# A change to a kernel

A Trainium2 kernel in Tile for eight cores. Each change is traced through the code before it is run; then its result is given, and at the end why.

## The inputs

From the reference program:

~~~python
kernel_name = 'mk_macaron_d1_jaxref_r4_912a2f'
_drawn_inputs = setup_float32
def setup_float32(seed: int=0):
    np.random.seed(seed)
    _w = jnp.asarray
    def _L0_attn_setup():
        import jax, jax.numpy as jnp
        import numpy as np
        D_MODEL = 256
        B, S = (4, 512)
        key = jax.random.key(0)
        k1, k2, k3 = jax.random.split(key, 3)
        scale = 1.0 / np.sqrt(D_MODEL)
        x = jax.random.normal(k1, (B, S, D_MODEL), dtype=jnp.float32)
        Wq = jax.random.normal(k2, (D_MODEL, D_MODEL), dtype=jnp.float32) * scale
        bq = jnp.zeros((D_MODEL,), dtype=jnp.float32)
        Wk = jax.random.normal(k3, (D_MODEL, D_MODEL), dtype=jnp.float32) * scale
        bk = jnp.zeros((D_MODEL,), dtype=jnp.float32)
        return {'x': x, 'Wq': Wq, 'bq': bq, 'Wk': Wk, 'bk': bk}
    _L0_attn_in = _L0_attn_setup()
    def _L0_ffn_setup():
        import jax, jax.numpy as jnp
        import numpy as np
        BLOCK = 16
        _GRID = jnp.array([0.0, 0.5, 1.0, 1.5, 2.0, 3.0, 4.0, 6.0], dtype=jnp.float32)
        _MID = jnp.array([0.25, 0.75, 1.25, 1.75, 2.5, 3.5, 5.0], dtype=jnp.float32)
        def fp4_quant_dequant(x):
            shape = x.shape
            xb = x.reshape(shape[:-1] + (shape[-1] // BLOCK, BLOCK))
            scale = jnp.max(jnp.abs(xb), axis=-1, keepdims=True) / 6.0
            scale = jnp.maximum(scale, jnp.float32(1e-12))
            xn = xb / scale
            idx = jnp.searchsorted(_MID, jnp.abs(xn))
            q = _GRID[idx] * jnp.sign(xn) * scale
            return q.reshape(shape)
        def fp4_linear(x, w):
            xq = fp4_quant_dequant(x)
            wq = fp4_quant_dequant(w)
            return jnp.einsum('bsk,nk->bsn', xq, wq)
        key = jax.random.key(0)
        k1, k2, k3, k4 = jax.random.split(key, 4)
        H, I = (256, 704)
        x = jax.random.normal(k1, (4, 1024, H), dtype=jnp.float32)
        w_gate = jax.random.normal(k2, (I, H), dtype=jnp.float32) * 0.02
        w_up = jax.random.normal(k3, (I, H), dtype=jnp.float32) * 0.02
        w_down = jax.random.normal(k4, (H, I), dtype=jnp.float32) * 0.02
        return {'x': x, 'w_gate': w_gate, 'w_up': w_up, 'w_down': w_down}
    _L0_ffn_in = _L0_ffn_setup()
    _d = {'L0_attn_x': _L0_attn_in['x'], 'L0_attn_Wq': _L0_attn_in['Wq'], 'L0_attn_bq': _L0_attn_in['bq'], 'L0_attn_Wk': _L0_attn_in['Wk'], 'L0_attn_bk': _L0_attn_in['bk'], 'L0_ffn_w_gate': _L0_ffn_in['w_gate'], 'L0_ffn_w_up': _L0_ffn_in['w_up'], 'L0_ffn_w_down': _L0_ffn_in['w_down']}
    _x0 = _d['L0_attn_x']
    _d['L0_attn_x'] = jax.random.normal(jax.random.fold_in(jax.random.key(0), 1), (32, 512, 256), dtype=_x0.dtype)
    del _x0
    return _d
def setup_float32(seed=0):
    import zlib
    import numpy as np
    out = dict(_drawn_inputs(seed))
    spreads = {'L0_attn_bq': (0.0, 0.8), 'L0_attn_bk': (0.0, 0.8)}
    factors = {'L0_ffn_w_gate': 2.695}
    for name, (base, spread) in spreads.items():
        noise = np.random.default_rng([zlib.crc32(name.encode()), seed]).standard_normal(out[name].shape)
        drawn = base * np.exp(spread * noise) if base else spread * noise
        out[name] = jnp.asarray(drawn.astype(out[name].dtype))
    for name, factor in factors.items():
        out[name] = (out[name] * factor).astype(out[name].dtype)
    return out
def setup_inputs():
    return {k: jnp.asarray(v).astype(jnp.bfloat16) for k, v in setup_float32(0).items()}
~~~

## The kernel

This version passes the check below. Lines that stand in the diff are not repeated here, as marked.

~~~python
import concourse.bass as bass
from concourse import mybir
from concourse.masks import make_identity
dt = mybir.dt
ALU = mybir.AluOpType
AF = mybir.ActivationFunctionType
AX = mybir.AxisListType
PSUM = bass.MemoryType.PSUM
BF = dt.bfloat16
F32 = dt.float32
D = 256
FF = 704
NB = 4
NT = 4
S = 512
P14 = float(2.0 ** 14)
RND = float(1.5 * 2.0 ** 32)
EPS = 1e-5
FLOOR = 1e-12
def input_shard_spec():
# ... lines 21 to 28 stand in the diff
    nc = tc.nc
    x, out = ins["L0_attn_x"], outs[0]
    groups = [list(range(8))]
    from contextlib import ExitStack
# ... lines 33 to 50 stand in the diff
        wqk = const.tile([128, 2, 2, D], BF, name="wqk")
        bq = const.tile([128, 2, 1], BF, name="bq")
        nc.sync.dma_start(out=wqk[:, 0], in_=ins["L0_attn_Wq"].rearrange("(c p) d -> p c d", p=128))
        nc.scalar.dma_start(out=wqk[:, 1], in_=ins["L0_attn_Wk"].rearrange("(c p) d -> p c d", p=128))
        nc.sync.dma_start(out=bq[:], in_=ins["L0_attn_bq"].rearrange("(c p o) -> p c o", p=128, o=1))
        ident = const.tile([128, 128], BF, name="ident")
# ... lines 57 to 65 stand in the diff
            sc = wprep.tile([n_part, nblk], F32, name=f"wsc{nblk}")
            nc.vector.tensor_scalar(out=sc[:], in0=mx[:], scalar1=1.0 / 6.0, scalar2=FLOOR,
                                    op0=ALU.mult, op1=ALU.max)
# ... lines 69 to 75 stand in the diff
            nc.vector.tensor_tensor(out=b3(y[:]), in0=b3(src), in1=bc(inv[:]), op=ALU.mult)
# ... lines 77 to 300 stand in the diff
                f1.C(p)
# ... lines 302 to 317 stand in the diff
        outv = out.rearrange("(r b) (p i) d -> b p r (i d)", r=8, i=NT)
        with tc.tile_pool(name="gu2", bufs=2, space=PSUM, reuse_waits="tile") as f2.gup:
            with tc.collective(replica_groups=groups, shared_outs=[r[:] for r in recv], sems=NB) as cc:
                f2.B(0)
                after(f2.silus[0], at.exps[-1])
                for p in range(8):
                    if p + 1 < 8:
                        f2.B(p + 1)
                    f2.C(p)
                    f2.Dn(p)
                    if p == 0:
                        f2.X(3)
                    if p % 2 == 1:
                        b = p // 2
                        inc = cc.remote_dma_broadcast_einops(recv[b][:], ob[b][:].rearrange("p i d -> p (i d)"),
                                                             remote_sem=cc.sems[b], repeat="R p f -> S p R f")
                for b in range(NB):
                    cc.wait_inc(cc.sems[b], inc, acquire=[recv[b][:]])
                    nc.sync.dma_start(out=outv[b], in_=recv[b][:])
~~~

## The check

Each version is built for the chip and then run in the instruction-level simulator with its race detector on. The run must end, and the outputs must be finite and agree with the reference within bounds. A version can fail by a data race, a semaphore race, a deadlock, NaN or inf, wrong values, a read of memory that it has not written, or a refusal by the build. The simulator fills memory that was never written with NaN and refuses most reads of bytes that still belong to an earlier tile. Tile gives a tile its slot at its first write; tiles of one tag take their slots in the order in which the code first writes them, while other ready work may be reordered; a deadlock over slots is found when the kernel is built.

## Change 1, to the kernel above

~~~diff
--- before.py
+++ after.py
@@ -21,8 +21,8 @@
     c8 = ("core_a", "core_b", "hbm")
     return {
         "L0_attn_x": (c8, None, None),
-        "L0_ffn_w_gate": (c8, None),
-        "L0_ffn_w_up": (c8, None),
+        "L0_ffn_w_gate": (("core_b", "hbm"), "core_a"),
+        "L0_ffn_w_up": (("core_b", "hbm"), "core_a"),
         "L0_ffn_w_down": ("hbm", ("core_a", "core_b")),
     }
 def kernel(tc, ins, outs):
@@ -33,18 +33,20 @@
     with ExitStack() as ctx:
         const = ctx.enter_context(tc.tile_pool(name="const", bufs=1))
         big = ctx.enter_context(tc.tile_pool(name="big", bufs=1))
-        work = ctx.enter_context(tc.tile_pool(name="work", bufs=3))
-        wprep = ctx.enter_context(tc.tile_pool(name="wprep", bufs=1))
+        work = ctx.enter_context(tc.tile_pool(name="work", bufs=2))
+        work3 = ctx.enter_context(tc.tile_pool(name="work3", bufs=3))
         small = ctx.enter_context(tc.tile_pool(name="small", bufs=6))
+        stat = ctx.enter_context(tc.tile_pool(name="stat", bufs=1))
         pst = ctx.enter_context(tc.tile_pool(name="pst", bufs=1, space=PSUM))
-        wgu_raw = const.tile([88, 2, D], BF, name="wgu_raw")
+        wgu_raw = const.tile([88, 2, 2, 128], BF, name="wgu_raw")
         wd_raw = const.tile([128, 176], BF, name="wd_raw")
         xin = [big.tile([128, NT, D], BF, name=f"xin{b}") for b in range(NB)]
-        nc.sync.dma_start(out=wgu_raw[:, 0, :], in_=ins["L0_ffn_w_gate"][:, :])
-        nc.scalar.dma_start(out=wgu_raw[:, 1, :], in_=ins["L0_ffn_w_up"][:, :])
-        wdv = ins["L0_ffn_w_down"].rearrange("(c b j) k -> c j b k", c=2, b=4)
-        for c in range(2):
-            nc.sync.dma_start(out=wd_raw[c * 64:(c + 1) * 64, :], in_=wdv[c])
+        for t in range(2):
+            for gu, nm in enumerate(("L0_ffn_w_gate", "L0_ffn_w_up")):
+                eng = nc.sync if gu == 0 else nc.scalar
+                eng.dma_start(out=wgu_raw[:, gu, t, :],
+                              in_=ins[nm].rearrange("(b t j) k -> t j b k", t=2, j=8)[t])
+        nc.sync.dma_start(out=wd_raw[:], in_=ins["L0_ffn_w_down"].rearrange("(b j) k -> j b k", j=16))
         for b in range(NB):
             eng = nc.scalar if b % 2 == 0 else nc.sync
             eng.dma_start(out=xin[b][:], in_=x[b].rearrange("(p i) d -> p i d", i=NT))
@@ -57,9 +59,12 @@
         make_identity(nc, ident[:])
         mhalf = const.tile([128, NT], F32, name="mhalf")
         nc.gpsimd.memset(mhalf[:], -0.5)
+        wdp = const.tile([128, 2, 64 + FF], BF, name="wdp")
+        nc.gpsimd.memset(wdp[:, :, 0:64], 0.0)
         mine = const.tile([128, 528], BF, name="mine")
         every = const.tile([128, 8, 528], BF, name="every")
-        def quant_weight(src, n_part, nblk, dst, post, perm):
+        def quant_weight(src, n_part, G, NBK, dst, post):
+            nblk = G * NBK
             mx = wprep.tile([n_part, nblk], F32, name=f"wmx{nblk}")
             nc.vector.tensor_reduce(out=mx[:], in_=src.rearrange("p (b j) -> p b j", j=16), axis=AX.X,
                                     op=ALU.max, apply_absolute_value=True)
@@ -69,7 +74,7 @@
             inv = wprep.tile([n_part, nblk], F32, name=f"winv{nblk}")
             nc.vector.reciprocal(out=inv[:], in_=sc[:])
             nc.vector.tensor_scalar(out=inv[:], in0=inv[:], scalar1=1.0 / P14, scalar2=None, op0=ALU.mult)
-            nc.vector.tensor_scalar(out=sc[:], in0=sc[:], scalar1=P14 * post, scalar2=None, op0=ALU.mult)
+            nc.gpsimd.tensor_scalar(out=sc[:], in0=sc[:], scalar1=P14 * post, scalar2=None, op0=ALU.mult)
             y = wprep.tile([n_part, nblk * 16], dt.float16, name=f"wy{nblk}")
             b3 = lambda t: t.rearrange("p (b j) -> p b j", j=16)
             bc = lambda t: t.unsqueeze(2).to_broadcast([n_part, nblk, 16])
@@ -77,224 +82,288 @@
             u = y[:].bitcast(dt.uint16)
             nc.vector.tensor_scalar(out=u, in0=u, scalar1=255.0, scalar2=None, op0=ALU.add)
             nc.vector.tensor_scalar(out=u, in0=u, scalar1=0xFE00, scalar2=None, op0=ALU.bitwise_and)
-            if perm:
-                dst_v = dst.rearrange("p (c j b) -> p c b j", j=16, b=4)
-                src_v = y[:].rearrange("p (c b j) -> p c b j", j=16, b=4)
-                sc_v = sc[:].rearrange("p (c b) -> p c b", b=4).unsqueeze(3).to_broadcast([n_part, nblk // 4, 4, 16])
-            else:
-                dst_v, src_v, sc_v = b3(dst), b3(y[:]), bc(sc[:])
-            nc.vector.tensor_tensor(out=dst_v, in0=src_v, in1=sc_v, op=ALU.mult)
+            nc.vector.tensor_tensor(
+                out=dst.rearrange("p (g j b) -> p g b j", j=16, b=NBK),
+                in0=y[:].rearrange("p (g b j) -> p g b j", j=16, b=NBK),
+                in1=sc[:].rearrange("p (g b) -> p g b", b=NBK).unsqueeze(3).to_broadcast([n_part, G, NBK, 16]),
+                op=ALU.mult)
         wq_gu = const.tile([88, 512], BF, name="wq_gu")
-        quant_weight(wgu_raw[:].rearrange("p g d -> p (g d)"), 88, 32, wq_gu[:], 1.0, True)
-        quant_weight(wd_raw[:], 128, 11, mine[:, 352:528], 0.5, False)
-        psw = pst.tile([128, 4, 88], BF, name="psw", tag="tr")
-        for kk in range(2):
-            for gu in range(2):
-                blk = wq_gu[:, gu * D + kk * 128: gu * D + (kk + 1) * 128]
-                nc.tensor.transpose(psw[:, kk * 2 + gu, :], blk, ident[:88, :88])
-        nc.vector.tensor_copy(out=mine[:, 0:352], in_=psw[:].rearrange("p a r -> p (a r)"))
+        with tc.tile_pool(name="wprep", bufs=1) as wprep, tc.high_priority():
+            quant_weight(wgu_raw[:].rearrange("p g t d -> p (g t d)"), 88, 4, 8, wq_gu[:], 1.0)
+            quant_weight(wd_raw[:], 128, 1, 11, mine[:, 352:528], 0.5)
+            psw = pst.tile([128, 4, 88], BF, name="psw", tag="tr")
+            for a in range(4):
+                nc.tensor.transpose(psw[:, a, :], wq_gu[:, a * 128:(a + 1) * 128], ident[:88, :88])
+            nc.scalar.copy(out=mine[:, 0:352], in_=psw[:].rearrange("p a r -> p (a r)"))
         with tc.collective(replica_groups=groups, shared_outs=[every[:]], sems=1) as cc:
             inc = cc.remote_dma_broadcast_einops(every[:], mine[:], remote_sem=cc.sems[0], repeat="R p f -> S p R f")
             cc.wait_inc(cc.sems[0], inc, acquire=[every[:]])
-        W = const.tile([128, 2, 2 * FF], BF, name="W")
-        for kk in range(2):
-            for gu in range(2):
-                a = kk * 2 + gu
-                nc.vector.tensor_copy(out=W[:, kk, gu * FF:(gu + 1) * FF].rearrange("p (r c) -> p r c", r=8),
-                                      in_=every[:, :, a * 88:(a + 1) * 88])
-        wdn = const.tile([128, 2, FF], BF, name="wdn")
-        for h in range(2):
-            nc.vector.tensor_copy(out=wdn[:, h].rearrange("p (c k) -> p c k", c=4),
-                                  in_=every[:, :, 352:528].rearrange("p (c h) k -> p h c k", h=2)[:, h])
-        wdp = const.tile([128, 2, FF], BF, name="wdp")
-        nc.gpsimd.tensor_copy(out=wdp[:].rearrange("p h (c j b) -> p (h c) b j", j=16, b=4),
-                              in_=wdn[:].rearrange("p h (c b j) -> p (h c) b j", j=16, b=4))
-        WD = const.tile([128, 6, D], BF, name="WD")
-        for half in range(2):
-            psd = pst.tile([128, 3, D], BF, name="psd", tag="tr")
-            for q in range(3):
-                kc = half * 3 + q
-                w = 128 if kc < 5 else 64
-                for h in range(2):
-                    nc.tensor.transpose(psd[:w, q, h * 128:(h + 1) * 128], wdp[:, h, kc * 128: kc * 128 + w], ident[:])
-            if half == 0:
-                nc.scalar.copy(out=WD[:, 0:3], in_=psd[:])
-            else:
-                nc.scalar.copy(out=WD[:, 3:5], in_=psd[:, 0:2])
-                nc.scalar.copy(out=WD[:64, 5], in_=psd[:64, 2])
-        wqkp = const.tile([128, 2, 2, D], BF, name="wqkp")
-        nc.gpsimd.tensor_copy(out=wqkp[:].rearrange("p w e (c j b) -> p (w e c) b j", j=16, b=4),
-                              in_=wqk[:].rearrange("p w e (c b j) -> p (w e c) b j", j=16, b=4))
+        W = const.tile([128, 2, 2, FF], BF, name="W")
+        WDa = const.tile([128, 6, D], BF, name="WDa")
+        WDb = const.tile([128, 6, D], BF, name="WDb")
         A = const.tile([128, 2, D], BF, name="A")
         cvec = const.tile([128, 2], F32, name="cvec")
-        for m in range(2):
-            psa = pst.tile([128, 512], F32, name="psa", tag="dn")
-            for ec in range(2):
-                nc.tensor.matmul(psa[:, 0:D], lhsT=wqkp[:, 0, ec, m * 128:(m + 1) * 128], rhs=wqkp[:, 1, ec, :],
-                                 start=(ec == 0), stop=(ec == 1))
-            nc.scalar.mul(out=A[:, m], in_=psa[:, 0:D], mul=1.0 / 16.0)
-            psc = pst.tile([128, 512], F32, name="psc", tag="dn")
-            for ec in range(2):
-                nc.tensor.matmul(psc[:, 0:1], lhsT=wqkp[:, 1, ec, m * 128:(m + 1) * 128], rhs=bq[:, ec, :],
-                                 start=(ec == 0), stop=(ec == 1))
-            nc.scalar.mul(out=cvec[:, m:m + 1], in_=psc[:, 0:1], mul=1.0 / 16.0)
-        nat = lambda t: t.rearrange("p (c b j) -> p c j b", j=16, b=4)
-        prm = lambda t: t.rearrange("p (c j b) -> p c j b", j=16, b=4)
-        def layernorm(src, dst, natural):
-            mv = small.tile([128, NT, 2], F32, name="mv")
-            for i in range(NT):
-                st = small.tile([128, 6], F32, name="st")
-                nc.vector.bn_stats(out=st[:], in_=src[:, i])
-                nc.vector.bn_aggr(out=mv[:, i], in_=st[:])
+        wqkp = const.tile([128, 2, 2, D], BF, name="wqkp")
+        def build_W():
+            for gu in range(2):
+                for kk in range(2):
+                    nc.vector.tensor_copy(
+                        out=W[:, kk, gu].rearrange("p (j r b) -> p r j b", j=16, r=4),
+                        in_=every[:, 4 * kk:4 * kk + 4, gu * 176:(gu + 1) * 176].rearrange("p r (j b) -> p r j b", b=11))
+            for h in range(2):
+                nc.gpsimd.tensor_copy(
+                    out=wdp[:, h, 64:].rearrange("p (j r b) -> p r j b", j=16, r=4),
+                    in_=every[:, :, 352:528].rearrange("p (r h) (j b) -> p h r j b", h=2, b=11)[:, h])
+        def build_WD():
+            for dst, off in ((WDa, 64), (WDb, 0)):
+                for half in range(2):
+                    psd = pst.tile([128, 3, D], BF, name="psd", tag="tr")
+                    for q in range(3):
+                        lo = off + (half * 3 + q) * 128
+                        w = min(128, 64 + FF - lo)
+                        for h in range(2):
+                            nc.tensor.transpose(psd[:w, q, h * 128:(h + 1) * 128], wdp[:, h, lo:lo + w], ident[:])
+                    if w == 128:
+                        nc.scalar.copy(out=dst[:, half * 3:half * 3 + 3], in_=psd[:])
+                    else:
+                        nc.scalar.copy(out=dst[:, 3:5], in_=psd[:, 0:2])
+                        nc.scalar.copy(out=dst[:64, 5], in_=psd[:64, 2])
+        def build_A():
+            nc.gpsimd.tensor_copy(out=wqkp[:].rearrange("p w e (c j b) -> p (w e c) b j", j=16, b=8),
+                                  in_=wqk[:].rearrange("p w e (c b j) -> p (w e c) b j", j=16, b=8))
+            for m in range(2):
+                psa = pst.tile([128, 512], F32, name="psa", tag="dn")
+                for ec in range(2):
+                    nc.tensor.matmul(psa[:, 0:D], lhsT=wqkp[:, 0, ec, m * 128:(m + 1) * 128], rhs=wqkp[:, 1, ec, :],
+                                     start=(ec == 0), stop=(ec == 1))
+                nc.scalar.mul(out=A[:, m], in_=psa[:, 0:D], mul=1.0 / 16.0)
+                psc = pst.tile([128, 512], F32, name="psc", tag="dn")
+                for ec in range(2):
+                    nc.tensor.matmul(psc[:, 0:1], lhsT=wqkp[:, 1, ec, m * 128:(m + 1) * 128], rhs=bq[:, ec, :],
+                                     start=(ec == 0), stop=(ec == 1))
+                nc.scalar.mul(out=cvec[:, m:m + 1], in_=psc[:, 0:1], mul=1.0 / 16.0)
+        nat = lambda t: t.rearrange("p (c b j) -> p c j b", j=16, b=8)
+        prm = lambda t: t.rearrange("p (c j b) -> p c j b", j=16, b=8)
+        def rsqrt(ve):
             rstd = small.tile([128, NT], F32, name="rstd")
-            nc.gpsimd.tensor_scalar(out=rstd[:], in0=mv[:, :, 1], scalar1=EPS, scalar2=None, op0=ALU.add)
-            nc.gpsimd.tensor_tensor(out=rstd[:], in0=rstd[:], in1=mhalf[:], op=ALU.pow)
-            for i in range(NT):
-                i_ap, o_ap = src[:, i], dst[:, i]
-                if natural:
-                    i_ap, o_ap = nat(i_ap), prm(o_ap)
-                nc.vector.tensor_scalar(out=o_ap, in0=i_ap, scalar1=mv[:, i, 0:1], scalar2=rstd[:, i:i + 1],
-                                        op0=ALU.subtract, op1=ALU.mult)
-        def quant(src, G, dst, nm):
-            mx = small.tile([128, G, 4], F32, name=f"{nm}mx")
-            nc.vector.tensor_reduce(out=mx[:], in_=src.rearrange("p (g j b) -> p g b j", j=16, b=4), axis=AX.X,
+            nc.gpsimd.tensor_tensor(out=rstd[:], in0=ve[:], in1=mhalf[:], op=ALU.pow)
+            return rstd
+        def block_scale_views(G, NBK):
+            v = lambda t: t.rearrange("p (g j b) -> p g j b", j=16, b=NBK)
+            bc = lambda t: t.unsqueeze(2).to_broadcast([128, G, 16, NBK])
+            return v, bc
+        def blockmax(src, G, NBK, nm):
+            mx = small.tile([128, G, NBK], F32, name=f"{nm}mx")
+            nc.vector.tensor_reduce(out=mx[:], in_=src.rearrange("p (g j b) -> p g b j", j=16, b=NBK), axis=AX.X,
                                     op=ALU.max, apply_absolute_value=True)
-            sc = small.tile([128, G, 4], BF, name=f"{nm}sc")
-            nc.vector.tensor_scalar(out=sc[:], in0=mx[:], scalar1=P14 / 6.0, scalar2=P14 * FLOOR,
-                                    op0=ALU.mult, op1=ALU.max)
-            inv = small.tile([128, G, 4], BF, name=f"{nm}inv")
+            return mx
+        def quantize(src, sc, dsc, dst, G, NBK, nm, eng):
+            inv = small.tile([128, G, NBK], BF, name=f"{nm}inv")
             with nc.allow_low_precision(reason="bf16 block scales"):
                 nc.vector.reciprocal(out=inv[:], in_=sc[:])
-            y = work.tile([128, G * 64], dt.float16, name=f"{nm}y")
-            v = lambda t: t.rearrange("p (g j b) -> p g j b", j=16, b=4)
-            bc = lambda t: t.unsqueeze(2).to_broadcast([128, G, 16, 4])
+            v, bc = block_scale_views(G, NBK)
+            y = work.tile([128, G * NBK * 16], dt.float16, name=f"{nm}y")
             nc.vector.tensor_tensor(out=v(y[:]), in0=v(src), in1=bc(inv[:]), op=ALU.mult)
             u = y[:].bitcast(dt.uint16)
             nc.vector.tensor_scalar(out=u, in0=u, scalar1=RND, scalar2=-RND, op0=ALU.add, op1=ALU.add)
-            nc.vector.tensor_tensor(out=v(dst), in0=v(y[:]), in1=bc(sc[:]), op=ALU.mult)
-        def transposes(src, nm):
+            eng.tensor_tensor(out=v(dst), in0=v(y[:]), in1=bc(dsc[:]), op=ALU.mult)
+        def plain_scale(mx, G, NBK, nm):
+            sc = small.tile([128, G, NBK], BF, name=f"{nm}sc")
+            nc.vector.tensor_scalar(out=sc[:], in0=mx[:], scalar1=P14 / 6.0, scalar2=P14 * FLOOR,
+                                    op0=ALU.mult, op1=ALU.max)
+            return sc
+        def transposes(src, nm, eng):
             pt = pst.tile([128, 2, S], BF, name="pt", tag="tr")
             for i in range(NT):
                 for kk in range(2):
                     nc.tensor.transpose(pt[:, kk, i * 128:(i + 1) * 128], src[:, i, kk * 128:(kk + 1) * 128], ident[:])
             t = work.tile([128, 2, S], BF, name=nm)
-            nc.scalar.copy(out=t[:], in_=pt[:])
+            if eng is nc.scalar:
+                eng.copy(out=t[:], in_=pt[:])
+            else:
+                eng.tensor_copy(out=t[:], in_=pt[:])
             return t
+        flat = lambda t: t[:].rearrange("p i d -> p (i d)")
         class FFN:
-            def __init__(self, src, dst, natural, final):
-                self.src, self.dst, self.natural, self.final = src, dst, natural, final
+            def __init__(self):
                 self.xqT, self.h, self.hq = {}, {}, {}
                 self.silus = []
-            def X(self, b):
-                xn = work.tile([128, NT, D], BF, name="xn")
-                layernorm(self.src[b], xn, self.natural)
-                xq = work.tile([128, NT, D], BF, name="xq")
-                quant(xn[:].rearrange("p i d -> p (i d)"), 16, xq[:].rearrange("p i d -> p (i d)"), "x")
-                self.xqT[b] = transposes(xq, "xqT")
             def B(self, p):
                 b, pair = divmod(p, 2)
-                h = self.h[p] = work.tile([128, 2, FF], BF, name="h")
+                h = self.h[p] = work3.tile([128, 2, FF], BF, name="h")
                 for q in range(2):
                     i = pair * 2 + q
                     g = self.gup.tile([128, 1536], F32, name="g")
+                    Wf = W[:].rearrange("p k g f -> p k (g f)")
                     for kk in range(2):
                         for lo, hi in ((0, 512), (512, 1024), (1024, 1408)):
                             nc.tensor.matmul(g[:, lo:hi], lhsT=self.xqT[b][:, kk, i * 128:(i + 1) * 128],
-                                             rhs=W[:, kk, lo:hi], start=(kk == 0), stop=(kk == 1))
-                    sg = work.tile([128, FF], BF, name="sg")
+                                             rhs=Wf[:, kk, lo:hi], start=(kk == 0), stop=(kk == 1))
+                    sg = work3.tile([128, FF], BF, name="sg")
                     self.silus.append(nc.scalar.activation(out=sg[:], in_=g[:, 0:FF], func=AF.Silu))
-                    nc.vector.tensor_tensor(out=h[:, q].rearrange("p (c j b) -> p c b j", j=16, b=4),
-                                            in0=g[:, FF:2 * FF].rearrange("p (c b j) -> p c b j", j=16, b=4),
-                                            in1=sg[:].rearrange("p (c b j) -> p c b j", j=16, b=4), op=ALU.mult)
+                    nc.vector.tensor_tensor(out=h[:, q], in0=g[:, FF:2 * FF], in1=sg[:], op=ALU.mult)
             def C(self, p):
-                hq = self.hq[p] = work.tile([128, 2, FF], BF, name="hq")
-                quant(self.h[p][:].rearrange("p q f -> p (q f)"), 22, hq[:].rearrange("p q f -> p (q f)"), "h")
+                hq = self.hq[p] = work.tile([128, 2 * FF], BF, name="hq")
+                hf = self.h[p][:].rearrange("p q f -> p (q f)")
+                sc = plain_scale(blockmax(hf, 2, 44, "h"), 2, 44, "h")
+                quantize(hf, sc, sc, hq[:], 2, 44, "h", nc.vector if p == 7 else nc.gpsimd)
             def Dn(self, p):
                 b, pair = divmod(p, 2)
                 hq = self.hq[p]
                 dn = pst.tile([128, 2, D], F32, name="dn", tag="dn")
+                hT = work.tile([128, 11, 128], BF, name="hT")
+                for lo, hi in ((0, 6), (6, 11)):
+                    ht = pst.tile([128, 6, 128], BF, name="ht", tag="tr")
+                    for k in range(lo, hi):
+                        nc.tensor.transpose(ht[:, k - lo], hq[:, k * 128:(k + 1) * 128], ident[:])
+                    nc.scalar.copy(out=hT[:, lo:hi], in_=ht[:, 0:hi - lo])
                 for q in range(2):
-                    ht = pst.tile([128, 6, 128], BF, name="ht", tag="tr")
-                    for kc in range(6):
-                        w = 128 if kc < 5 else 64
-                        nc.tensor.transpose(ht[:w, kc], hq[:, q, kc * 128:kc * 128 + w], ident[:])
-                    hT = work.tile([128, 6, 128], BF, name="hT")
-                    nc.scalar.copy(out=hT[:, 0:5], in_=ht[:, 0:5])
-                    nc.scalar.copy(out=hT[:64, 5], in_=ht[:64, 5])
-                    r = self.src[b][:, pair * 2 + q]
-                    nc.tensor.matmul(dn[:, q], lhsT=ident[:], rhs=nat(r) if self.natural else r, start=True, stop=False)
-                    for kc in range(6):
-                        w = 128 if kc < 5 else 64
-                        nc.tensor.matmul(dn[:, q], lhsT=hT[:w, kc], rhs=WD[:w, kc], start=False, stop=(kc == 5))
-                o = self.dst[b][:, pair * 2:pair * 2 + 2]
-                if self.final:
-                    nc.scalar.copy(out=o.rearrange("p q (c b j) -> p (q c) b j", j=16, b=4),
-                                   in_=dn[:].rearrange("p q (c j b) -> p (q c) b j", j=16, b=4))
-                else:
-                    nc.scalar.copy(out=o, in_=dn[:])
+                    nc.tensor.matmul(dn[:, q], lhsT=ident[:], rhs=self.resid(b, pair * 2 + q), start=True, stop=False)
+                    if q == 0:
+                        for k in range(5):
+                            nc.tensor.matmul(dn[:, q], lhsT=hT[:, k], rhs=WDa[:, k], start=False, stop=False)
+                        nc.tensor.matmul(dn[:, q], lhsT=hT[:64, 5], rhs=WDa[:64, 5], start=False, stop=True)
+                    else:
+                        nc.tensor.matmul(dn[:, q], lhsT=hT[64:, 5], rhs=WDb[64:, 0], start=False, stop=False)
+                        for k in range(5):
+                            nc.tensor.matmul(dn[:, q], lhsT=hT[:, 6 + k], rhs=WDb[:, 1 + k], start=False, stop=(k == 4))
+                for q in range(2):
+                    self.evac(b, pair * 2 + q, dn[:, q])
+        class FFN1(FFN):
+            def X(self, b):
+                src = xin[b]
+                mv = small.tile([128, NT, 2], F32, name="mv")
+                for i in range(NT):
+                    st = small.tile([128, 6], F32, name="st")
+                    nc.vector.bn_stats(out=st[:], in_=src[:, i])
+                    nc.vector.bn_aggr(out=mv[:, i], in_=st[:])
+                ve = small.tile([128, NT], F32, name="ve")
+                nc.gpsimd.tensor_scalar(out=ve[:], in0=mv[:, :, 1], scalar1=EPS, scalar2=None, op0=ALU.add)
+                rstd = rsqrt(ve)
+                nmr = small.tile([128, NT], F32, name="nmr")
+                nc.vector.scalar_tensor_tensor(out=nmr[:], in0=mv[:, :, 0], scalar=-1.0, in1=rstd[:],
+                                               op0=ALU.mult, op1=ALU.mult)
+                xn = work.tile([128, NT, D], BF, name="xn")
+                for i in range(NT):
+                    if b < 2:
+                        nc.scalar.activation(out=prm(xn[:, i]), in_=nat(src[:, i]), func=AF.Identity,
+                                             scale=rstd[:, i:i + 1], bias=nmr[:, i:i + 1])
+                    else:
+                        nc.gpsimd.tensor_scalar(out=prm(xn[:, i]), in0=nat(src[:, i]), scalar1=rstd[:, i:i + 1],
+                                                scalar2=nmr[:, i:i + 1], op0=ALU.mult, op1=ALU.add)
+                xq = work.tile([128, NT, D], BF, name="xq")
+                sc = plain_scale(blockmax(flat(xn), 8, 8, "x"), 8, 8, "x")
+                quantize(flat(xn), sc, sc, flat(xq), 8, 8, "x", nc.vector if b < 2 else nc.gpsimd)
+                self.xqT[b] = transposes(xq, "xqT", nc.scalar)
+            def resid(self, b, i):
+                return nat(xin[b][:, i])
+            def evac(self, b, i, dn):
+                nc.scalar.activation(out=x1[b][:, i], in_=dn, func=AF.Copy, accum_out=s1[:, b, i:i + 1])
+                junk = work.tile([128, D], BF, name="junk")
+                nc.scalar.activation(out=junk[:], in_=dn, func=AF.Square, accum_out=q1[:, b, i:i + 1])
+        class FFN2(FFN):
+            def X(self, b):
+                ve = small.tile([128, NT], F32, name="ve")
+                nc.gpsimd.tensor_scalar(out=ve[:], in0=q2[:, b], scalar1=1.0 / D, scalar2=EPS, op0=ALU.mult, op1=ALU.add)
+                rstd = rsqrt(ve)
+                fl = small.tile([128, NT], F32, name="fl")
+                nc.vector.scalar_tensor_tensor(out=fl[:], in0=ve[:], scalar=P14 * FLOOR, in1=rstd[:],
+                                               op0=ALU.mult, op1=ALU.mult)
+                mx = blockmax(flat(x2c[b]), 8, 8, "x")
+                tok = lambda t: t[:].rearrange("p (i c) b -> p i (c b)", c=2)
+                row = lambda t: t[:].unsqueeze(2).to_broadcast([128, NT, 16])
+                sc = small.tile([128, 8, 8], F32, name="xsf")
+                nc.vector.scalar_tensor_tensor(out=tok(sc), in0=tok(mx), scalar=P14 / 6.0, in1=row(fl),
+                                               op0=ALU.mult, op1=ALU.max)
+                dsc = small.tile([128, 8, 8], BF, name="xsc")
+                nc.vector.tensor_tensor(out=tok(dsc), in0=tok(sc), in1=row(rstd), op=ALU.mult)
+                xq = work.tile([128, NT, D], BF, name="xq")
+                quantize(flat(x2c[b]), sc, dsc, flat(xq), 8, 8, "x", nc.gpsimd)
+                self.xqT[b] = transposes(xq, "xqT", nc.vector)
+            def resid(self, b, i):
+                return x2c[b][:, i]
+            def evac(self, b, i, dn):
+                nc.scalar.activation(out=ob[b][:, i].rearrange("p (c b j) -> p c b j", j=16, b=8),
+                                     in_=dn.rearrange("p (c j b) -> p c b j", j=16, b=8),
+                                     func=AF.Identity, bias=mean1[:, b, i:i + 1])
         class Attn:
-            def __init__(self, src, dst):
-                self.src, self.dst = src, dst
+            def __init__(self):
                 self.xn, self.xT, self.qT, self.pr = {}, {}, {}, {}
                 self.exps = []
             def X(self, b):
-                xn = self.xn[b] = work.tile([128, NT, D], BF, name="axn")
-                layernorm(self.src[b], xn, False)
-                xT = self.xT[b] = transposes(xn, "axT")
+                nc.vector.tensor_scalar(out=mean1[:, b], in0=s1[:, b], scalar1=1.0 / D, scalar2=None, op0=ALU.mult)
+                nc.vector.tensor_scalar(out=nmean1[:, b], in0=s1[:, b], scalar1=-1.0 / D, scalar2=None, op0=ALU.mult)
+                m2 = small.tile([128, NT], F32, name="m2")
+                nc.vector.tensor_tensor(out=m2[:], in0=mean1[:, b], in1=mean1[:, b], op=ALU.mult)
+                ve = small.tile([128, NT], F32, name="ve")
+                nc.vector.scalar_tensor_tensor(out=ve[:], in0=q1[:, b], scalar=1.0 / D, in1=m2[:],
+                                               op0=ALU.mult, op1=ALU.subtract)
+                nc.gpsimd.tensor_scalar(out=ve[:], in0=ve[:], scalar1=0.0, scalar2=EPS, op0=ALU.max, op1=ALU.add)
+                rstd = rsqrt(ve)
+                nmr = small.tile([128, NT], F32, name="nmr")
+                nc.vector.tensor_tensor(out=nmr[:], in0=nmean1[:, b], in1=rstd[:], op=ALU.mult)
+                xn = self.xn[b] = work3.tile([128, NT, D], BF, name="axn")
+                for i in range(NT):
+                    nc.gpsimd.tensor_scalar(out=xn[:, i], in0=x1[b][:, i], scalar1=rstd[:, i:i + 1],
+                                            scalar2=nmr[:, i:i + 1], op0=ALU.mult, op1=ALU.add)
+                xT = self.xT[b] = transposes(xn, "axT", nc.vector)
                 qT = self.qT[b] = work.tile([128, 2, S], BF, name="qT")
                 for m in range(2):
-                    pq = self.psp.tile([128, S], F32, name="pq", tag="s")
+                    pq = pst.tile([128, S], F32, name="pq", tag="dn")
                     for kk in range(2):
                         nc.tensor.matmul(pq[:], lhsT=A[:, kk, m * 128:(m + 1) * 128], rhs=xT[:, kk, :],
                                          start=(kk == 0), stop=(kk == 1))
                     nc.scalar.activation(out=qT[:, m], in_=pq[:], func=AF.Identity, bias=cvec[:, m:m + 1])
             def S1(self, u):
                 b, i = divmod(u, NT)
-                ps = self.psp.tile([128, S], F32, name="ps", tag="s")
+                ps = self.psp.tile([128, S], F32, name="ps", bufs=3)
                 for kk in range(2):
                     nc.tensor.matmul(ps[:], lhsT=self.qT[b][:, kk, i * 128:(i + 1) * 128], rhs=self.xT[b][:, kk, :],
                                      start=(kk == 0), stop=(kk == 1))
                 nm = small.tile([128, 1], F32, name="nm")
                 nc.vector.tensor_reduce(out=nm[:], in_=ps[:], axis=AX.X, op=ALU.max, negate=True)
-                e = work.tile([128, S], BF, name="e")
+                e = work3.tile([128, S], BF, name="e")
                 rs = small.tile([128, 1], F32, name="rs")
                 self.exps.append(nc.scalar.activation(out=e[:], in_=ps[:], func=AF.Exp, bias=nm[:], accum_out=rs[:]))
                 ri = small.tile([128, 1], F32, name="ri")
                 nc.vector.reciprocal(out=ri[:], in_=rs[:])
-                pr = self.pr[u] = work.tile([128, S], BF, name="pr")
-                nc.vector.tensor_scalar(out=pr[:], in0=e[:], scalar1=ri[:], scalar2=-2.0 / S, op0=ALU.mult, op1=ALU.add)
+                pr = self.pr[u] = work3.tile([128, S], BF, name="pr")
+                nc.gpsimd.tensor_scalar(out=pr[:], in0=e[:], scalar1=ri[:], scalar2=-2.0 / S, op0=ALU.mult, op1=ALU.add)
             def S2(self, u):
                 b, i = divmod(u, NT)
                 pr, xn = self.pr[u], self.xn[b]
-                pp = self.psp.tile([128, NT, 128], BF, name="pp", tag="s")
+                pp = self.psp.tile([128, NT, 128], BF, name="pp", bufs=1)
                 for t in range(NT):
                     nc.tensor.transpose(pp[:, t], pr[:, t * 128:(t + 1) * 128], ident[:])
                 pT = work.tile([128, NT, 128], BF, name="pT")
-                nc.scalar.copy(out=pT[:], in_=pp[:])
+                nc.vector.tensor_copy(out=pT[:], in_=pp[:])
                 if i % 2 == 0:
-                    self.pv = self.psp.tile([128, 2, D], F32, name="pv", tag="s")
+                    self.pv = self.psp.tile([128, 2, D], F32, name="pv", bufs=2)
                 pv = self.pv[:, i % 2]
                 nc.tensor.matmul(pv, lhsT=ident[:], rhs=xn[:, i], start=True, stop=False)
-                nc.tensor.matmul(pv, lhsT=ident[:], rhs=self.src[b][:, i], start=False, stop=False)
+                nc.tensor.matmul(pv, lhsT=ident[:], rhs=x1[b][:, i], start=False, stop=False)
                 for t in range(NT):
                     nc.tensor.matmul(pv, lhsT=pT[:, t], rhs=xn[:, t], start=False, stop=(t == NT - 1))
-                if i % 2 == 1:
-                    nc.scalar.copy(out=self.dst[b][:, i - 1:i + 1], in_=self.pv[:])
+                nc.scalar.activation(out=x2c[b][:, i], in_=pv, func=AF.Identity, bias=nmean1[:, b, i:i + 1])
+                junk = work.tile([128, D], BF, name="junk")
+                nc.scalar.activation(out=junk[:], in_=x2c[b][:, i], func=AF.Square, accum_out=q2[:, b, i:i + 1])
         def after(later, earlier):
             tc.add_manual_dep(later.ins, earlier.ins.name,
                               mybir.DependencyInfo(mybir.DependencyClass.NoSync, mybir.DependencyReason.DATA),
                               reason="one activation table switch per phase")
         x1 = [big.tile([128, NT, D], BF, name=f"x1_{b}") for b in range(NB)]
-        x2 = x1
+        x2c = [big.tile([128, NT, D], BF, name=f"x2c{b}") for b in range(NB)]
         ob = xin
         recv = [big.tile([128, 8, NT * D], BF, name=f"recv{b}") for b in range(NB)]
-        f1 = FFN(xin, x1, True, False)
-        at = Attn(x1, x2)
-        f2 = FFN(x2, ob, False, True)
+        s1, q1, q2, mean1, nmean1 = (stat.tile([128, NB, NT], F32, name=n) for n in ("s1", "q1", "q2", "mean1", "nmean1"))
+        f1, at, f2 = FFN1(), Attn(), FFN2()
         with tc.tile_pool(name="gu1", bufs=2, space=PSUM) as f1.gup:
             f1.X(0)
+            with tc.high_priority():
+                build_W()
             f1.X(1)
             f1.B(0)
+            build_WD()
             for p in range(8):
                 if p + 1 < 8:
                     f1.B(p + 1)
@@ -302,16 +371,19 @@
                 f1.Dn(p)
                 if p % 2 == 0 and p // 2 + 2 < NB:
                     f1.X(p // 2 + 2)
-        with tc.tile_pool(name="att", bufs=6, space=PSUM, reuse_waits="tile") as at.psp:
+                if p == 2:
+                    build_A()
+        with tc.tile_pool(name="att", bufs=1, space=PSUM, reuse_waits="tile") as at.psp:
             at.X(0)
             at.X(1)
             at.S1(0)
+            at.S1(1)
             after(at.exps[0], f1.silus[-1])
             for u in range(16):
-                if u + 1 < 16:
-                    at.S1(u + 1)
+                if u + 2 < 16:
+                    at.S1(u + 2)
                 at.S2(u)
-                if u % 4 == 1 and u // 4 + 2 < NB:
+                if u % 4 == 0 and u // 4 + 2 < NB:
                     at.X(u // 4 + 2)
                 if u % 4 == 1 and u > 4:
                     f2.X(u // 4 - 1)
~~~

### Trace

1. Hunks in order.
 (a) Shard spec: gate/up rows over core_b,hbm and columns over core_a, so 176×128 per core.
 (b) Pools: `work` 3 to 2 bufs, new `work3` and `stat`, `wprep` moved. Loads are reshaped into `wgu_raw[88,2,2,128]` and `wd_raw[128,176]`.
 (c) `wdp[128,2,768]` with a 64-column zero pad. `quant_weight` takes G and NBK; one op moves to gpsimd.
 (d) W, WDa, WDb and A are built in functions; `psw` evacuation goes to scalar.
 (e) Block interleave 4 to 8 over D, and 44 over FF.
 (f) FFN split into FFN1/FFN2; LayerNorm statistics from `accum_out` into s1, q1, q2; x2 becomes centred `x2c`.
 (g) Attn: `pq` moves to tag "dn"; ps/pp/pv get 3/1/2 bufs; S1 runs two ahead.

2. Weight indices. Load partition p = j8*11+b holds row b*16+t*8+j8. Transpose a = gu*2+t lands at `mine` column gu*176+t*88+j8*11+b = gu*176+j16*11+b. `build_W` reads `"p r (j b)"` with b=11 from ranks 4kk..4kk+3. Is core_a the high rank digit? The removed `"p (c h) k -> p h c k"` had h=hbm as the lowest digit and (core_a, core_b) above it, so kk=core_a fits, and the local r is core_b*2+hbm, the row shard. W position j*44+r*11+b is feature r*176+b*16+j. `plain_scale(blockmax(hf, 2, 44, ...))` uses the same order, so blocks of 16 agree.

3. Down weights. `quant_weight(wd_raw[:], 128, 1, 11, ...)` writes 352+j*11+b; `wdp[:, h, 64:]` is again (j r b) with r=(core_a,core_b). Partition j*8+b gives output columns h*128+j*8+b, the `prm` order with b=8. `nat` on the residual and `wqkp` with b=8 match.

4. `build_WD`. Offset 64: lo = 64,192,320 then 448,576,704, with the last w = 768-704 = 64, taking the else branch. Offset 0: lo up to 640, w=128 throughout; columns 0..63 are the memset pad. hT block 5 covers hq 640..767: rows 0..63 are q0 features 640..703 (`WDa[:64, 5]`), rows 64.. are q1 features 0..63 (`WDb[64:, 0]`). Block 6+k starts at q1 feature 64+128k, and WDb[:,1+k] has lo=128(k+1), the same feature. `WDa[64:,5]` is never written and never read.

5. Row tiles in one bank: `hT[:64, 5]` and `hT[64:, 5]` both write the bank of `dn`. The Trainium skill warns that different row tiles writing one bank at once collide. Between the two stands the q=1 `lhsT=ident[:]` matmul with K=128, using every row group; accumulation pins it before the second and bank order after the first. The two half-height matmuls are never adjacent. Start of q=1 clears the whole bank's bits, but q=0 has already ended with `stop=True`, and data survives.

6. PSUM space: tr 1 + dn 1 + gu1 6 = 8. Attention: 3+1+2 = 6 plus 2 = 8. `pv` is [128,2,256] F32, one bank. ACT reads pv[:,0] while PE next writes pv[:,1]: same tile and bank across two engines, which Tile serializes.

7. SBUF in bytes: big 90112, const about 32224, work 22272*2 = 44544, work3 8320*3 = 24960, small about 10944, stat 320, wprep about 1952: near 205000 against about 212,800. The margin exceeds 5 KiB.

8. Slots in `work` with 2 bufs: can a third tile be needed before its predecessor's reader? xqT in f1: X(2) follows B(1), X(3) follows B(3); closed. Attention: at.X(2) is at u=0 while xT[0]/qT[0] are read through S1(3), written at u=1. X(2) holds "tr" meanwhile; S1(3) needs neither "tr" nor "dn", so it can go ahead. At u=4, X(3) waits for S1(7), written at u=5, likewise free of both tags.

9. f2: X(2) is called at u=13, and its xqT needs slot xqT[0], read by B(0) and B(1), written later. pt holds "tr" until that copy. B(0) needs g (attention banks, freed by S2(14), S2(15), which use psp only), h and sg from work3. `after(f2.silus[0], at.exps[-1])` needs S1(15), which is independent. So B(0) and B(1) run, the copy runs, then Dn(0) gets "tr".

10. X(3) is written after Dn(0); its xqT waits for xqT[1], read by B(2) and B(3); B(3) stands after Dn(1), and Dn(1) wants "tr", held by X(3)'s pt. Does B(3) need Dn(1)? h[3] reuses h[0], released by C(0); g is freed by silu and the multiply; sg has three slots. None involve Dn(1). Order B(2), B(3), copy, Dn(1) exists, and ready work may be reordered. It is a stall rather than a cycle, provided the collective's `with` is no scheduling wall; the printed code does not show one.

11. work3: pr[u+2] is written before S2(u) reads pr[u]: u, u+1, u+2 fill three slots. axn: X(3) at u=4 follows S2(3), the last reader of xn[0]. h keeps at most three.

12. Statistics. `accum_out` into unset s1/q1/q2: the surviving `rs` is fresh per use too, and the skill's accumulator is an output. All (b,i) are written before at.X(b) or f2.X(b) reads. Variance q1/D - mean² is clamped at 0. Attention adds combinations of xn, whose row mean is zero, so x2's mean is mean1: x2c takes bias nmean1, and the final evac adds mean1 back.

13. FFN2 scale: fl = P14*FLOOR*ve*rstd = P14*FLOOR*sqrt(ve); sc is the max with raw block maxima; inv=1/sc; dsc=sc*rstd restores normalization. `tok` gives [128,4,16], matching `row`. The fp16 grid and RND step are unchanged.

14. Engines: the new gpsimd operands (xn, xq, hq, pr, sc, wdp) are all SBUF; PSUM reads are on vector and scalar. Pointer scalars are fp32. Views have three free dims, as `prm`/`nat` had. `wprep` is a closure variable bound before its call. `mine` is fully written (352+176) before the broadcast.

15. Weighing: indices, banks and statistics close. The riskiest access is X(3)'s xqT write with one slot fewer while "tr" is held; `h = self.h[p] = work3.tile(...)` with three slots lets B(3) run before Dn(1) and closes it. The forecast is a pass; the remaining risk is a build-time slot deadlock.

Verdict before the run: it passes the check (chance of passing: 75 in 100).

### Result

The version failed with a data race.

~~~text
concourse.bass_interp.WorkerRaceCondition: Worker process crashed during simulation: 1 (exit code 1), 2 (exit code 1), 3 (exit code 1), 4 (exit code 1), 5 (exit code 1), 6 (exit code 1), 7 (exit code 1), 8 (exit code 1)
Worker 1 raised bass_rust.PsumBankConflict: PSUM bank conflict (core 0): PE WRITE(dn_398) and the earlier PE WRITE(dn_398) both use PSUM bank 1, partitions 0-31, and nothing orders them: the earlier instruction is PE instruction #220 and engine PE is only synchronized with PE instructions through #190. PSUM collision: two Tensor Engine matmuls from different row tiles (stationary operands at SBUF partitions 0 and 64, tiling mode 64x128) write the same PSUM bank quadrant (partitions 0-127 and 0-127) without ordering. The PE array runs different row tiles of one tiling mode concurrently; on trn2 [cut]
Prior Instruction I-421 :  PE Matmult out=[dt.float32@dn_398_set:[[512, 128], [1, 256]]] in=[dt.bfloat16@WDa_189_set+1280:[[1536, 64], [1, 256]], dt.bfloat16@hT_399_set+640:[[1408, 64], [1, 128]]] start_tensor_calc=False stop_tensor_calc=True tile_size=(64, 128) tile_position=(0, 0) ldweights=False  layer=timed_kernel
Current Instruction I-423 :  PE Matmult out=[dt.float32@dn_398_set+256:[[512, 128], [1, 256]]] in=[dt.bfloat16@WDb_190_set+98304:[[1536, 64], [1, 256]], dt.bfloat16@hT_399_set+90752:[[1408, 64], [1, 128]]] start_tensor_calc=False stop_tensor_calc=False tile_size=(64, 128) tile_position=(64, 0) ldweights=False  layer=timed_kernel
Prior Instruction Traceback:
File "kernel.py", line 371, in kernel
f1.Dn(p)
File "kernel.py", line 225, in Dn
nc.tensor.matmul(dn[:, q], lhsT=hT[:64, 5], rhs=WDa[:64, 5], start=False, stop=True)
~~~

## Trying a fix

The message names two matmuls into `dn_398`, PSUM bank 1: I-421, `hT[:64, 5]` with `WDa[:64, 5]`, at row tile (0, 0), and I-423, `hT[64:, 5]` with `WDb[64:, 0]`, at (64, 0), both of size (64, 128). I-421 is PE #220; PE is synchronized only through #190. Step 5 saw the pair but took the K=128 residual matmul between them for an ordering, and queue order does not supply one across row tiles. The change brought the second row tile in by packing the q=0 tail and the first 64 q=1 features into block 5. A repair must remove one row tile; separate banks are not free, since tr, dn and gu1 fill all eight. `WDb[:64, 0]` already holds the transposed zero pad, so q=1 can use all 128 rows. No other printed matmul starts at partition 64.

~~~diff
--- before.py
+++ after.py
@@ -225,5 +225,5 @@
                         nc.tensor.matmul(dn[:, q], lhsT=hT[:64, 5], rhs=WDa[:64, 5], start=False, stop=True)
                     else:
-                        nc.tensor.matmul(dn[:, q], lhsT=hT[64:, 5], rhs=WDb[64:, 0], start=False, stop=False)
+                        nc.tensor.matmul(dn[:, q], lhsT=hT[:, 5], rhs=WDb[:, 0], start=False, stop=False)
                         for k in range(5):
                             nc.tensor.matmul(dn[:, q], lhsT=hT[:, 6 + k], rhs=WDb[:, 1 + k], start=False, stop=(k == 4))
~~~

The q=1 product now spans 128 rows, so no matmul starts at partition 64; the 64-row tail at partition 0 beside full-height ones stood in the passing kernel. Rows 0 to 63 of `hT[:, 5]` are finite q=0 values times written zeros, so the sum is unchanged. No tile or bank is added. What weighs against a pass is a fault hidden by the early stop, in the attention phase, the centred statistics or FFN2's scales. Chance of passing: 83 in 100.

The patched version passed the check.

The pass confirms that a full-height `hT[:, 5]` with `WDb[:, 0]` removes the reported conflict and keeps the outputs within bounds; the patched version was not run on a chip. The patch cures the fault: the 64-row tile at partition 64 is gone, and no wait is added. It gives up only the half-height form of the first q=1 product, and it now relies on the 64 zero columns of `wdp`. Removing a row tile was not the only possible repair, as the text before the run put it: a real wait between the two matmuls would also order them. The code shows no further place to mend.

## Why change 1 failed

The deciding rule is in the message and on the Trainium skill's PSUM page: different row tiles may not write one bank at the same time, and software must order them. Before the change, the half-height matmul `lhsT=hT[:w, kc]` with w=64 always started at partition 0, so only one row tile of that mode existed.

The harm on a chip is unclear. The skill gives errors and wrong sums as measured for colliding row tiles, and it also states that matmuls start and complete in program order.

The trace in hindsight. Step 5 reached the right pair and quoted the hazard, then closed it with "accumulation pins it before the second and bank order after the first" and "The two half-height matmuls are never adjacent". Non-adjacency is not synchronization. The start partitions 0 and 64 and the one `dn` bank were printed in the code, so the pair could be found without a run.

Step 15 repeated the error by writing that banks close and ranking a slot stall as the main risk. The stall suspected in steps 9 and 10 is not a second fault: the patched version keeps those slots and orders, and it passes.

The recount of steps 4 and 7 holds: the last w is 64, and the listed pool sums give 205056 bytes against about 212,800.

To carry over. When a change splits a contraction so that matmuls start at different SBUF partitions, list the row tiles that write each PSUM bank and quadrant. Two different ones of one tiling mode call for a cure such as separate banks, real synchronization, or full-height operands (here with zero padding) in their place; an intervening matmul in the queue is not accepted as ordering.
